# A change to a kernel

A Trainium2 kernel in raw Bass. Each change is traced through the code before it is run; then its result is given, and at the end why.

## The inputs

From the reference program:

~~~python
kernel_name = 'mk_xattn_ffn_d4_seqx_r8_46c2b9'
~~~

The reference program's inputs, by name, type and shape:

~~~text
x: float32 [32, 128, 128]
ctx_1024: float32 [32, 77, 128]
L0_xattn_Wq: float32 [128, 128]
L0_xattn_bq: float32 [128]
L0_xattn_Wk: float32 [128, 128]
L0_xattn_bk: float32 [128]
L0_xattn_Wv: float32 [128, 128]
L0_xattn_bv: float32 [128]
L0_xattn_Wo: float32 [128, 128]
L0_xattn_bo: float32 [128]
L0_ffn_Wq: float32 [128, 512]
L0_ffn_Wk: float32 [128, 512]
L0_ffn_Ws: float32 [128, 40]
L0_ffn_Wd: float32 [128, 40]
L0_ffn_Wv: float32 [5, 128, 64]
L0_ffn_Wo: float32 [5, 64, 128]
L1_xattn_Wq: float32 [128, 128]
L1_xattn_bq: float32 [128]
L1_xattn_Wk: float32 [128, 128]
L1_xattn_bk: float32 [128]
L1_xattn_Wv: float32 [128, 128]
L1_xattn_bv: float32 [128]
L1_xattn_Wo: float32 [128, 128]
L1_xattn_bo: float32 [128]
L1_ffn_attn_norm_w: float32 [128]
L1_ffn_ffn_norm_w: float32 [128]
L1_ffn_wq: float32 [128, 128]
L1_ffn_wk: float32 [32, 128]
L1_ffn_wv: float32 [32, 128]
L1_ffn_wo: float32 [128, 128]
L1_ffn_gate_w: float32 [8, 128]
L1_ffn_expert_w: float32 [8, 128, 128]
L2_ffn_clip_x: float32 [1]
L2_ffn_clip_down: float32 [1]
L2_ffn_w_gate: float32 [352, 128]
L2_ffn_w_up: float32 [352, 128]
L2_ffn_w_down: float32 [128, 352]
L3_xattn_Wq: float32 [128, 128]
L3_xattn_Wk: float32 [128, 128]
L3_xattn_Wv: float32 [128, 128]
L3_xattn_Wo: float32 [128, 128]
L3_ffn_w1: float32 [128, 512]
L3_ffn_b1: float32 [512]
L3_ffn_w2: float32 [512, 128]
L3_ffn_b2: float32 [128]
~~~

## The kernel

This version passes the check below. Parts that the changes do not touch are left out, as marked.

~~~python
import concourse.bass as bass
from concourse import mybir
from contextlib import ExitStack
FP32 = mybir.dt.float32
BF16 = mybir.dt.bfloat16
ACT = mybir.ActivationFunctionType
ALU = mybir.AluOpType
X, XY = mybir.AxisListType.X, mybir.AxisListType.XY
BATCH, TOK, CH, CTX = 32, 128, 128, 77
SEQS = 4
NG = BATCH // SEQS
W = SEQS * TOK
# ... lines 13 to 26 left out
NCTX = 2
AHEAD = 4
NCONST, NLATER = 11, 26
SLOT_ROW = (0, 2, 1, 3)
# ... lines 31 to 37 stand in the diff
        "eheahaeeeagcfeefacbehfhfbbgieeecibbhfihfgeibicffbihihicbgjdjjjkhdchlkgcddldlkhmhkeellemelfefileiiefl"
        "mefgeeiimmehihfefgnnfnfjnnjhjjnhkngnnkdnldnhdlhdlnknmlgnknlllmdmhilneheimamaeeaeiainbibffnegnenenini"
        "nhbihnfnfbbjcgjnjenjecehbhnffnbecgnbnfiifkhnclhckaaglaaddlkhddlmlhdkmilibliemleeemebimiefefibnecfnef"
        "enebjjgfnnjbfjnnhehcgnnkfnnbfhbhlngclnkmhbnlhngkcililcnkmhlalaahdamlidiidmddebbmieibeicnenbnfjfebnjn"
# ... lines 42 to 47 left out
    ("C", "tensor"):
# ... lines 49 to 73 left out
    ("B", "vector"):
        "bbbbbbbbbbbbbbbbbbbbbbbbbbbbbbbb",
    ("C", "vector"):
# ... lines 77 to 86 stand in the diff
        "aaaabaaaabaaddaaaddaaadadabddaddafdfdaddabddddfdfdddddbddfdddfdddbddfddddbfddddffddddbddddffdddddddd"
        "fddddfddff",
}
# ... lines 90 to 148 left out
class Count:
    def __init__(self):
        self.given, self.seen = {}, {}
    def give(self, sem):
        self.given[sem.name] = self.given.get(sem.name, 0) + 1
        return sem
    def next(self, sem):
        self.seen[sem.name] = self.seen.get(sem.name, 0) + 1
        return self.seen[sem.name]
    def last(self, sem):
        return self.given[sem.name]
class Item:
    def __init__(self, bank, full, drained, n):
        self.bank, self.full, self.drained, self.n = bank, full, drained, n
# ... lines 163 to 183 left out
def four_layers(nc, d, out, spill):
    ctx = ExitStack()
    with ctx:
        def sb(name, shape, dt=FP32):
            return ctx.enter_context(nc.sbuf_tensor(name, shape, dt))
        def sem(name):
# ... lines 190 to 195 stand in the diff
        diag = sb("diag", [128, SUBS, QUADS])
        subone = sb("subone", [128, SUBS])
        subscale = sb("subscale", [128, SUBS])
# ... lines 199 to 212 left out
        w1q, w1k, w1v, w1o = (sb(f"w1{n}", [128, 128]) for n in "qkvo")
        b1q, b1k, b1v = (sb(f"b1{n}", [128, 1]) for n in "qkv")
        b1o = sb("b1o", [128, 128])
# ... lines 216 to 235 left out
        arena = sb("arena", [128, ARENA])
        at = [0]
        def part(*shape):
# ... lines 239 to 242 left out
            assert at[0] <= ARENA, at[0]
# ... lines 244 to 251 left out
        S = Ring(pairs, [sem(f"s_full{i}") for i in range(2)], [sem(f"s_drained{i}") for i in range(2)])
        E = Ring(singles, [sem(f"e_full{i}") for i in range(4)], [sem(f"e_drained{i}") for i in range(4)])
        C = Count()
        class Norm:
            def __init__(self, name):
# ... lines 257 to 259 left out
                self.var, self.ready, self.n = sem(f"{name}_var"), sem(f"{name}_rstd_ready"), sem(f"{name}_n")
        xg = [part(SEQS, CH) for _ in range(NG)]
        resident = at[0]
        w0q, w0k, w0v, w0o, b0v, b0o = (part(128) for _ in range(6))
# ... lines 264 to 269 left out
        aT0 = part(W)
# ... lines 271 to 275 left out
        ln0, lnf, ln1, lng, lnm, ln2, lnq = (Norm(n) for n in ("ln0", "lnf", "ln1", "lng", "lnm", "ln2", "lnq"))
# ... lines 277 to 299 left out
        pT1, aT1 = nT1, q1
# ... lines 301 to 311 left out
        nm, nTm = part(SEQS, CH), part(W)
# ... lines 313 to 315 left out
        moe = part(CH, ME)
# ... lines 317 to 322 left out
        xn_place = resident + NG * SEQS * CTX + NG * SEQS * CH + 3 * BATCH * TOK
        xn = [arena[:, xn_place + i * W:xn_place + (i + 1) * W] for i in range(NG)]
        moe_last = arena[:, xn_place + NG * W:xn_place + NG * W + CH * ME].rearrange("p (c e) -> p c e", c=CH)
# ... lines 326 to 328 left out
        at[0] = resident
        kf3, v3 = part(NG, SEQS * CTX), part(NG, SEQS * CH)
# ... lines 331 to 333 left out
        at[0] = kept
# ... lines 335 to 337 left out
        hid, n4, nT4, aT3, n3 = part(4, W), part(SEQS, CH), part(W), part(W), part(SEQS, CH)
        assert layer2 <= xn_at and at[0] + 2 * SEQS * CH <= layer2_end, (layer2, xn_at, layer2_end)
# ... lines 340 to 343 left out
        x3 = xg
        hwork = part(3, W)
        ln3, ln4 = Norm("ln3"), Norm("ln4")
        dn = part(SEQS, CH)
# ... lines 348 to 355 left out
        sil = [e3[:, i, 0:W] for i in range(3)]
        x_in = [sem(f"x_in{i}") for i in range(NG)]
        ctx0_in, ctx_in = [sem(f"ctx0_in{i}") for i in range(2)], [sem(f"ctx_in{i}") for i in range(NCTX)]
# ... lines 359 to 368 stand in the diff
        x2_max, x2_p, g_h = sem("x2_max"), sem("x2_p"), sem("g_h")
        spilled = sem("spilled")
        w_ready, clip_exp = sem("w_ready"), sem("clip_exp")
        a_done, amax_ready, sx_ready = sem("a_done"), sem("amax_ready"), sem("sx_ready")
        xn_in = [sem(f"xn_in{i}") for i in range(NG - 1)]
        b_q = sem("b_q")
        centre_ready = sem("centre_ready")
        x3_sub, x3_vd, c_zeroed, b1q_ready = sem("x3_sub"), sem("x3_vd"), sem("c_zeroed"), sem("b1q_ready")
        ainv_ready = sem("ainv_ready")
        c_q, c_first, c_clip, c_xb, c_added = sem("c_q"), sem("c_first"), sem("c_clip"), sem("c_xb"), sem("c_added")
        y_stored = [sem(f"y_stored{i}") for i in range(2)]
# ... lines 380 to 383 left out
        def tokens(b):
            return slice(b * TOK, (b + 1) * TOK)
        def quad(g):
            return slice(32 * g, 32 * g + 32)
# ... lines 388 to 390 left out
        row = lambda v: v.rearrange("(a p) -> a p", a=1).broadcast_to([128, v.shape[0]])
        LOADS = {
            "x0": [(w, d["L0_xattn_W" + n]) for w, n in ((w0q, "q"), (w0k, "k"), (w0v, "v"), (w0o, "o"))]
            + [(b0q[:], col(d["L0_xattn_bq"])), (b0k[:], col(d["L0_xattn_bk"])),
               (b0v, row(d["L0_xattn_bv"])), (b0o, row(d["L0_xattn_bo"]))],
# ... lines 396 to 400 left out
            "x1": [(w[:], d["L1_xattn_W" + n]) for w, n in ((w1q, "q"), (w1k, "k"), (w1v, "v"), (w1o, "o"))]
            + [(b1q[:], col(d["L1_xattn_bq"])), (b1k[:], col(d["L1_xattn_bk"])), (b1v[:], col(d["L1_xattn_bv"])),
               (b1o[:], row(d["L1_xattn_bo"]))],
# ... lines 404 to 409 left out
            "b": [(clips[:, 0:1], d["L2_ffn_clip_x"].rearrange("(a p) -> a p", a=1).broadcast_to([128, 1])),
                  (clips[:, 1:2], d["L2_ffn_clip_down"].rearrange("(a p) -> a p", a=1).broadcast_to([128, 1]))]
# ... lines 412 to 421 left out
        CENTRED = [("x0", w0q, 128), ("f0", wsv[:], NV + 2 * NGATE), ("f0", wsq[:], SH * SHD), ("f0", wsk[:], SH * SHD),
                   ("x1", w1q[:], 128), ("f1", wgq[:], 128), ("f1", wgk[:], 128), ("f1", wgv[:], 32)]
        @block.tensor
        def _(pe):
# ... lines 426 to 429 left out
            def mask_blocks(o, pairs_of, blocks):
                for rows, k0, n, mask in blocks:
                    for p in pairs_of:
                        for i in range(2):
                            r = 2 * p + i
                            width = mask.shape[1]
                            ins = mm(by_slot(o[p].bank, i, rows, n)[:, :, k0:k0 + width], identb[quad(r), 32 * r:32 * r + rows.stop - rows.start],
                                     mask[quad(r)].unsqueeze(1).broadcast_to([32, SUBS, width]), start=False, stop=True)
                        if mask is blocks[-1][3]:
                            ins.then_inc(o[p].full, 1)
            def keys_after(keys):
                return [(quad(c), min(32 * c, keys - 1), keys, after[:, 0:max(keys - 32 * c, 1)]) for c in reversed(range(QUADS))]
# ... lines 442 to 454 left out
                for _ in range(int(FILL[step][k])):
                    mm(o.bank[:, 0:128], ident[:], ident[:], start=True, stop=True)
            def transpose4(o, src, rows=128, cols=128):
# ... lines 458 to 463 stand in the diff
                pe.wait_ge(o.drained, o.n)
                keep(o, "x0p0")
                pe.wait_ge(ctx0_in[g % 2], 16 * (g // 2 + 1))
                if g == 0:
                    pe.wait_ge(loaded["x0"], NLOAD["x0"])
                mm(o.bank[:, 0:SEQS * CTX], w0k, ctxT0[g % 2], start=True, stop=True).then_inc(o.full, 1)
                yield
                o = E.take("x0", g, "n")
                pe.wait_ge(o.drained, o.n)
                keep(o, "x0p1")
                pe.wait_ge(ln0.n, C.next(ln0.n))
                transpose4(o, n0).then_inc(o.full, 1)
                yield
                o = E.take("x0", g, "v")
                pe.wait_ge(o.drained, o.n)
                keep(o, "x0p2")
                for b in range(SEQS):
                    ins = mm(o.bank[0:CTX, tokens(b)], ctxT0[g % 2][:, b * CTX:(b + 1) * CTX], w0v, start=True, stop=True)
                ins.then_inc(o.full, 1)
                yield
                o = E.take("x0", g, "q")
                pe.wait_ge(o.drained, o.n)
                keep(o, "x0p3")
                n = E["x0", g, "n"]
# ... lines 488 to 492 left out
            def x0s(g):
                for b in range(SEQS):
                    for pairs_of in units("x0"):
                        yield
                        o = take_pairs("x0", g, pairs_of, lambda p: (2 * b + p,))
                        keep(o[pairs_of[0]], "x0s0")
                        if b == 0 and 0 in pairs_of:
                            k, q = E["x0", g, "k"], E["x0", g, "q"]
                            pe.wait_ge(k.drained, k.n + 1)
                            pe.wait_ge(q.drained, q.n + 1)
                        for j in range(SUBS):
                            for p in pairs_of:
                                for i in range(2):
                                    rows = quad(2 * p + i)
                                    ins = mm(o[p].bank[0:CTX, 512 * i + 128 * j:512 * i + 128 * j + 128], sub0[rows, b, j, :],
                                             q0[rows, tokens(b)], start=True, stop=True)
                                if j == SUBS - 1:
                                    ins.then_inc(o[p].full, 1)
            def x0v(g):
                for b in range(SEQS):
                    yield
                    o = E.take("x0", g, "av", b)
                    pe.wait_ge(o.drained, o.n)
                    keep(o, "x0v0")
                    pe.wait_ge(x0_v, C.next(x0_v))
                    for u in (2 * b, 2 * b + 1):
                        s = S["x0", g, u]
                        pe.wait_ge(s.drained, s.n + 1)
                    for j in range(SUBS):
                        for q in range(QUADS):
                            ins = mm(o.bank[quad(q), 0:TOK], vdiag0[0:CTX, b % 2, q, 32 * j:32 * j + 32],
                                     e0[0:CTX, (2 * SEQS * g + 2 * b + q // 2) % 3, (q % 2) * 512 + 128 * j:(q % 2) * 512 + 128 * j + 128],
                                     start=(j == 0), stop=(j == SUBS - 1))
                    ins.then_inc(o.full, 1)
                yield
# ... lines 528 to 538 stand in the diff
                o = E.take("f0", g, "n")
                pe.wait_ge(o.drained, o.n)
                keep(o, "f0p0")
                pe.wait_ge(lnf.n, C.next(lnf.n))
                transpose4(o, nf).then_inc(o.full, 1)
                for b in range(SEQS):
# ... lines 545 to 554 left out
                    mm(o.bank[:, 0:NV + 2 * NGATE], nTf[:, tokens(b)], wsv[:], start=True, stop=True).then_inc(o.full, 1)
            def f0s(g):
                for b in range(SEQS):
                    for w, name in ((wsq, "q"), (wsk, "k")):
# ... lines 559 to 568 left out
                        for t in range(4):
                            ins = mm(o.bank[:, tokens(t)], w[:, t * 128:(t + 1) * 128], nTf[:, tokens(b)], start=True, stop=True)
# ... lines 571 to 632 left out
            def x1(g):
# ... lines 634 to 638 left out
                if g == 0:
                    pe.wait_ge(loaded["x1"], NLOAD["x1"])
                mm(o.bank[:, 0:SEQS * CTX], w1k[:], ctxT[g % NCTX], start=True, stop=True).then_inc(o.full, 1)
                yield
                o = E.take("x1", g, "v")
                pe.wait_ge(o.drained, o.n)
                keep(o, "x11")
                for b in range(SEQS):
                    ins = mm(o.bank[0:CTX, tokens(b)], ctxT[g % NCTX][:, b * CTX:(b + 1) * CTX], w1v[:], start=True, stop=True)
                ins.then_inc(o.full, 1)
                yield
                o = E.take("x1", g, "n")
                pe.wait_ge(o.drained, o.n)
                keep(o, "x12")
                pe.wait_ge(ln1.n, C.next(ln1.n))
                transpose4(o, n1).then_inc(o.full, 1)
                yield
                o = E.take("x1", g, "q")
                pe.wait_ge(o.drained, o.n)
                keep(o, "x13")
                n = E["x1", g, "n"]
# ... lines 660 to 665 left out
                o = E.take("x1", g, "s")
                pe.wait_ge(o.drained, o.n)
                keep(o, "x14")
                for name in "kq":
                    c = E["x1", g, name]
                    pe.wait_ge(c.drained, c.n + 1)
                for b in range(SEQS):
                    ins = mm(o.bank[:, b * CTX:(b + 1) * CTX], q1[:, tokens(b)], kf1[:, b * CTX:(b + 1) * CTX], start=True, stop=True)
                ins.then_inc(o.full, 1)
                yield
                o = E.take("x1", g, "p")
                pe.wait_ge(o.drained, o.n)
                keep(o, "x15")
                pe.wait_ge(x1_p, C.next(x1_p))
                transpose4(o, work1, 128, CTX).then_inc(o.full, 1)
                yield
                o = E.take("x1", g, "a")
                pe.wait_ge(o.drained, o.n)
                keep(o, "x16")
                for name in "pv":
                    c = E["x1", g, name]
                    pe.wait_ge(c.drained, c.n + 1)
                for b in range(SEQS):
                    ins = mm(o.bank[:, tokens(b)], vg1[0:CTX, b, :], pT1[0:CTX, tokens(b)], start=True, stop=True)
                ins.then_inc(o.full, 1)
                yield
# ... lines 692 to 701 stand in the diff
                o = E.take("f1", g, "n")
                pe.wait_ge(o.drained, o.n)
                keep(o, "f1p0")
# ... lines 705 to 724 left out
                for b in range(SEQS):
                    ins = mm(o.bank[:, 32 * b:32 * b + 32], nTg[:, tokens(b)], wgv[:], start=True, stop=True)
                ins.then_inc(o.full, 1)
            def f1s(g):
                for b in range(SEQS):
                    for pairs_of in units("f1"):
# ... lines 731 to 739 left out
                        for v in range(2):
                            for p in pairs_of:
                                for i in range(2):
                                    rows = quad(2 * p + i)
                                    mm(o[p].bank[:, 512 * i + 256 * v:512 * i + 256 * v + 256], qg[rows, v, tokens(b)],
# ... lines 745 to 806 left out
            def m1(g):
# ... lines 808 to 842 left out
                transpose4(o, xg[g]).then_inc(o.full, 1)
# ... lines 844 to 1103 left out
            merge(ORDER["C", "tensor"], {"a": down, "b": x3p, "c": x3s, "d": x3t, "e": x3v, "f": f3})
        @block.scalar
        def _(act):
# ... lines 1107 to 1117 left out
            def x0p(g):
# ... lines 1119 to 1126 left out
                for j in range(SUBS):
                    ins = copy(sub0[:, :, j, :], o.bank[:, 0:SEQS * CTX].rearrange("p (b t) -> p b t", b=SEQS),
                               bias=b0ks[:, j:j + 1], scale=subscale[:, j:j + 1])
# ... lines 1130 to 1135 left out
                if g == 0:
                    act.wait_ge(loaded["x0"], NLOAD["x0"])
# ... lines 1138 to 1142 left out
                copy(q0, o.bank[:, 0:W], bias=b0q[:]).then_inc(o.drained, 1)
            def x0s(g):
                for u in range(2 * SEQS):
                    yield
                    act.wait_ge(x0_max, C.next(x0_max))
# ... lines 1148 to 1151 left out
                    for i in range(8):
                        ins = act.activation(e0[0:CTX, (2 * SEQS * g + u) % 3, tokens(i)], o.bank[0:CTX, tokens(i)], ACT.Exp,
                                             bias=negmax0[0:CTX, u, i:i + 1], accum_out=zsum0[0:CTX, u, i:i + 1])
                    ins.then_inc(o.drained, 1)
                    if u % 2:
                        act.drain().then_inc(C.give(x0_sums), 1)
            def x0v(g):
                for b in range(SEQS):
# ... lines 1160 to 1162 left out
                    copy(aT0[:, tokens(b)], o.bank[:, 0:TOK]).then_inc(o.drained, 1)
# ... lines 1164 to 1197 left out
            def f0t(g):
                for b in range(SEQS):
# ... lines 1200 to 1207 left out
                    for i in range(SH):
                        ins = act.activation(pF[:, tokens(i)], o.bank[:, tokens(i)], ACT.Exp,
                                             bias=negF[:, b % 2, i:i + 1], accum_out=zF[:, b, i:i + 1])
# ... lines 1211 to 1238 left out
            def x1(g):
                yield
                if g == 0:
                    act.wait_ge(loaded["x1"], NLOAD["x1"])
                o = E["x1", g, "k"]
                act.wait_ge(o.full, o.n)
                copy(kf1, o.bank[:, 0:SEQS * CTX], bias=b1k[:]).then_inc(o.drained, 1)
# ... lines 1246 to 1254 left out
                copy(q1, o.bank[:, 0:W], bias=b1qs[:], scale=float(CH) ** -0.5).then_inc(o.drained, 1)
                yield
                act.wait_ge(x1_max, C.next(x1_max))
# ... lines 1258 to 1268 left out
                copy(aT1, o.bank[:, 0:W], bias=b1v[:]).then_inc(o.drained, 1)
            def f1p(g):
# ... lines 1271 to 1274 left out
                apply_norm(lng, hres[g % 2], xg[g], lng.rstd, lng.shift).then_inc(C.give(g_h), 1)
# ... lines 1276 to 1314 left out
            def m1(g):
# ... lines 1316 to 1364 left out
                apply_norm(lnq, n2, xg[g], lnq.rstd, lnq.shift).then_inc(C.give(lnq.n), 1)
# ... lines 1366 to 1437 left out
            def x3p(g):
# ... lines 1439 to 1442 left out
                for j in range(SUBS):
                    ins = copy(sub3[g % 2][:, :, j, :], kf3[:, g, :].rearrange("p (b t) -> p b t", b=SEQS),
                               bias=onerow[:, SLOT_ROW[j]:SLOT_ROW[j] + 1], scale=subscale[:, SLOT_HEAD[j]:SLOT_HEAD[j] + 1])
# ... lines 1446 to 1470 left out
            def f3(g):
# ... lines 1472 to 1475 left out
                for t in range(0, 4, 2):
# ... lines 1477 to 1479 left out
                    act.activation(hid[:, t, :], o.bank[:, 0:W], ACT.Relu, bias=b31[:, t:t + 1]).then_inc(o.drained, 1)
            merge(ORDER["C", "scalar"], {"a": down, "b": x3p, "d": x3t, "f": f3})
        @block.vector
        def _(dve):
# ... lines 1484 to 1499 left out
            def add_to_x(o, x):
                dve.wait_ge(o.full, o.n)
                tt(x, by_seq(o.bank), x, ALU.add).then_inc(o.drained, 1)
            def x0p(g):
                x = xg[g]
                yield
                dve.wait_ge(x_in[g], 16)
                stats(ln0, x).then_inc(C.give(ln0.var), 1)
                if g == 0:
                    dve.wait_ge(consts, NCONST)
                    dve.wait_ge(loaded["x0"], NLOAD["x0"])
                    tt(b0ks[:], subscale[:], b0k[:].broadcast_to([128, SUBS]), ALU.mult).then_inc(b0ks_ready, 1)
                yield
                o = E["x0", g, "v"]
                dve.wait_ge(o.full, o.n)
                if g:
                    dve.wait_ge(x0_v, SEQS * g)
                tt(vg0[0:CTX], by_seq(o.bank)[0:CTX], b0v[0:CTX].unsqueeze(1).broadcast_to([CTX, SEQS, CH]), ALU.add)\
                    .then_inc(o.drained, 1)
            def x0s(g):
                for u in range(2 * SEQS):
                    yield
                    o = S["x0", g, u]
                    dve.wait_ge(o.full, o.n)
                    reduce(negmax0[0:CTX, u, :], o.bank[0:CTX, :].rearrange("p (i t) -> p i t", i=8), ALU.max, negate=True)\
                        .then_inc(C.give(x0_max), 1)
            def x0v(g):
                for b in range(SEQS):
                    yield
                    dve.wait_ge(x0_sums, C.next(x0_sums))
                    dve.reciprocal(rz0[0:CTX, b, :], zsum0[0:CTX, 2 * b:2 * b + 2, :].rearrange("p u i -> p (u i)"))\
                        .then_inc(C.give(dve_step), 1)
                    if b >= 2 or g:
                        v = E["x0", g, "av", b - 2] if b >= 2 else E["x0", g - 1, "av", SEQS + b - 2]
                        dve.wait_ge(v.full, v.n)
                    if b == 0:
                        v = E["x0", g, "v"]
                        dve.wait_ge(v.drained, v.n + 1)
                    dve.wait_ge(dve_step, C.last(dve_step))
                    tt(vdiag0[0:CTX, b % 2].rearrange("p q (j c) -> p q j c", j=SUBS)[:, :, :, 0:HDIM],
                       vg0[0:CTX, b, :].rearrange("p (q j d) -> p q j d", q=QUADS, j=SUBS),
# ... lines 1541 to 1547 stand in the diff
                def view(t):
                    return t.rearrange("p (b s e) -> p b s e", b=SEQS, e=n_)
                first, t1, t2 = (view(tsel[:, i * size:(i + 1) * size]) for i in range(3))
                m = tm[:, 0, 0:SEQS * segs].rearrange("p (b s) -> p b s", b=SEQS)
                r = tm[:, 1, 0:SEQS * segs].rearrange("p (b s) -> p b s", b=SEQS)
                def wide(v):
                    return v.unsqueeze(3).broadcast_to([128, SEQS, segs, n_])
                src = logits
                for i in range(2):
# ... lines 1557 to 1570 left out
                    if i == 0:
                        ts(t2, first, -BIG, None, ALU.mult).then_inc(C.give(dve_step), 1)
                        dve.wait_ge(dve_step, C.last(dve_step))
                        tt(t2, t2, logits, ALU.add).then_inc(C.give(dve_step), 1)
                        dve.wait_ge(dve_step, C.last(dve_step))
                        src = t2
                tt(mask, first, t1, ALU.add).then_inc(C.give(dve_step), 1)
                dve.wait_ge(dve_step, C.last(dve_step))
            def f0p(g):
                x = xg[g]
                yield
                o = E["x0", g, "o"]
# ... lines 1583 to 1593 left out
                yield from top2(gates[g % 2], xvs[:, :, NV:].rearrange("p b (s e) -> p b s e", e=SE),
                                rank5[:].unsqueeze(1).unsqueeze(1).broadcast_to([128, SEQS, 2 * SH, SE]), tselF, tmF, 2 * SH, SE, logits_ready)
                yield
                dve.wait_ge(f0_sig, C.next(f0_sig))
                ts(gexp, gexp, 1.0, None, ALU.add).then_inc(C.give(dve_step), 1)
# ... lines 1599 to 1612 left out
            def f0o(g):
                def head_wide(v):
                    return v.unsqueeze(2).broadcast_to([128, SH, SHD])
                for b in range(SEQS):
# ... lines 1617 to 1639 left out
                    tt(oprod[:, :, 0:256], oprod[:, :, 0:256], oprod[:, :, 256:512], ALU.add).then_inc(C.give(dve_step), 1)
                    dve.wait_ge(dve_step, C.last(dve_step))
                    yield
                    tt(oprod[:, :, 0:128], oprod[:, :, 0:128], oprod[:, :, 128:256], ALU.add).then_inc(C.give(dve_step), 1)
# ... lines 1644 to 1647 left out
                    tt(ys[:, b % 2, 0:NV].rearrange("p (e k) -> p e k", e=SE), oprod[:, :, 0:64], oprod[:, :, 64:128], ALU.add)\
# ... lines 1649 to 1652 left out
                    tt(xg[g][:, b, :], o.bank[:, 0:CH], xg[g][:, b, :], ALU.add).then_inc(o.drained, 1)
            def x1(g):
                x = xg[g]
                yield
                o = E["x1", g, "v"]
# ... lines 1658 to 1663 left out
                stats(ln1, x).then_inc(C.give(ln1.var), 1)
                yield
                o = E["x1", g, "s"]
                dve.wait_ge(o.full, o.n)
                scores = o.bank[:, 0:SEQS * CTX].rearrange("p (b s) -> p b s", b=SEQS)
                for r in range(TOPK // 8):
# ... lines 1670 to 1678 left out
                    if r == 0:
                        ts(neg1, top8[:, :, 0, 0], -1.0, None, ALU.mult).then_inc(C.give(x1_max), 1)
# ... lines 1681 to 1686 left out
                reduce(z1, work1, ALU.add).then_inc(C.give(dve_step), 1)
                dve.wait_ge(dve_step, C.last(dve_step))
                dve.reciprocal(z1, z1).then_inc(C.give(dve_step), 1)
# ... lines 1690 to 1696 stand in the diff
                yield
                o = E["x1", g, "o"]
                dve.wait_ge(o.drained, o.n + 1)
# ... lines 1700 to 1724 left out
            def f1t(g):
                for b in range(SEQS):
# ... lines 1727 to 1736 left out
                    tt(qmG[:, b % 2], o.bank[:, 0:256].rearrange("p (v c) -> p v c", v=2), qg[:, :, tokens(b)], ALU.add)\
                        .then_inc(o.drained, 1)
            def f1v(g):
# ... lines 1740 to 1754 left out
                tt(hres[g % 2], by_seq(o.bank), hres[g % 2], ALU.add).then_inc(o.drained, 1)
            def m1(g):
# ... lines 1757 to 1764 left out
                tt(lnm.mv[:, :, 1], lnm.mv[:, :, 1], msq, ALU.add).then_inc(C.give(lnm.var), 1)
# ... lines 1766 to 1774 left out
                tt(clog, clog, cmax.unsqueeze(2).broadcast_to([128, SEQS, ME]), ALU.subtract).then_inc(C.give(m_c), 1)
# ... lines 1776 to 1780 left out
                reduce(cmax, two, ALU.add).then_inc(C.give(dve_step), 1)
# ... lines 1782 to 1787 left out
                tt(comb, two, cmax.unsqueeze(2).broadcast_to([128, SEQS, ME]), ALU.mult).then_inc(C.give(m_comb), 1)
                for b in range(SEQS):
# ... lines 1790 to 1793 left out
                    reduce(nm[:, b, :], moe_of(g, b), ALU.add).then_inc(C.give(m_used), 1)
                yield
                dve.wait_ge(m_used, C.last(m_used))
                tt(x, x, nm, ALU.add).then_inc(C.give(m_x), 1)
# ... lines 1798 to 1809 left out
                reduce(z2, p2, ALU.add).then_inc(C.give(dve_step), 1)
# ... lines 1811 to 1813 left out
                tt(work2, p2, z2.unsqueeze(2).broadcast_to([128, SEQS, CTX]), ALU.mult).then_inc(C.give(x2_p), 1)
# ... lines 1815 to 1817 left out
                tt(x, by_seq(o.bank), x, ALU.add).then_inc(o.drained, 1)
# ... lines 1819 to 1824 left out
            def quantise(dst, src, inverse, w):
                ts(w, src, inverse, ROUND, ALU.mult, ALU.add).then_inc(C.give(dve_step), 1)
# ... lines 1827 to 1877 left out
            ts(sigm[:], clipe[:], 1.0, None, ALU.add).then_inc(C.give(dve_step), 1)
# ... lines 1879 to 1915 left out
            def down(g):
# ... lines 1917 to 1930 left out
                tt(dn, by_seq(o.bank), dscaleB[:].unsqueeze(1).broadcast_to([128, SEQS, CH]), ALU.mult).then_inc(o.drained, 1)
                dve.wait_ge(o.drained, o.n + 1)
                tt(x, x, dn, ALU.add).then_inc(c_added, 1)
# ... lines 1934 to 1976 left out
            def x3v(g):
                for b in range(SEQS):
# ... lines 1979 to 1986 left out
                    tt(aT3[:, tokens(b)], o.bank[:, 0:128], rz3[:, b % 2, :], ALU.mult).then_inc(o.drained, 1)
                yield
                add_to_x(E["x3", g, "o"], x3[g])
            def f3(g):
# ... lines 1991 to 1997 left out
                for t in (1, 3):
# ... lines 1999 to 2001 left out
                    ts(hid[:, t, :], o.bank[:, 0:W], b31[:, t:t + 1], 0.0, ALU.add, ALU.max).then_inc(o.drained, 1)
# ... lines 2003 to 2006 left out
                tt(x, by_seq(o.bank), x, ALU.add).then_inc(o.drained, 1)
            merge(ORDER["C", "vector"], {"a": down, "b": x3p, "c": x3s, "d": x3t, "e": x3v, "f": f3})
        @block.gpsimd
        def _(pool):
# ... lines 2011 to 2027 left out
            done(pool.tensor_tensor(subone[:], subone[:], subscale[:], ALU.add))
            done(pool.tensor_scalar(subscale[:], subone[:], float(HDIM) ** -0.5, None, ALU.mult))
            assert k[0] == NCONST, k[0]
            def constants(g):
                n = [0]
                def then(ins):
                    n[0] += 1
                    ins.then_inc(later, 1)
                    pool.wait_ge(later, n[0])
# ... lines 2037 to 2039 left out
                then(pool.iota(rank5[:], pattern=[[-1, SE]], base=SE, channel_multiplier=0, allow_small_or_imprecise_dtypes=True))
                then(pool.memset(ys, 0.0))
                yield
                then(pool.tensor_copy(identb[:], ident[:]))
                then(pool.memset(blockrow[:], 0.0))
                for q in range(1, QUADS):
                    then(pool.affine_select(out=blockrow[:], in_=blockrow[:], compare_op=ALU.is_ge, fill=32.0 * q, base=32 * q - 1,
# ... lines 2047 to 2049 left out
                then(pool.iota(ahead, pattern=[[-1, TOK]], base=0, channel_multiplier=1, allow_small_or_imprecise_dtypes=True))
                then(pool.tensor_scalar(ahead, ahead, blockrow[:], 0.0, ALU.subtract, ALU.is_ge))
                then(pool.tensor_scalar(after[:], ahead, 1.0, BIG, ALU.subtract, ALU.mult))
                then(pool.iota(ahead, pattern=[[1, TOK]], base=-96, channel_multiplier=-1, allow_small_or_imprecise_dtypes=True))
                then(pool.tensor_scalar(ahead, ahead, blockrow[:], 0.0, ALU.add, ALU.is_ge))
                then(pool.tensor_scalar(before[:], ahead, 1.0, BIG, ALU.subtract, ALU.mult))
                yield
                then(pool.memset(onerow[:], 0.0))
                for q in range(QUADS):
                    then(pool.affine_select(out=onerow[:], in_=onerow[:], compare_op=ALU.not_equal, fill=1.0, base=-32 * q,
                                            pattern=[[-8, SUBS]], channel_multiplier=1))
                for v in range(2):
                    then(pool.tensor_tensor(half[:, v:v + 1], subone[:, 1 - v:2 - v], subone[:, 3 - v:4 - v], ALU.add))
                yield
                then(pool.memset(onesd[:], 0.0))
                then(pool.memset(onesd[:, 24:32], 1.0))
                then(pool.iota(rank8[:], pattern=[[-1, ME]], base=ME, channel_multiplier=0, allow_small_or_imprecise_dtypes=True))
                yield
                then(pool.memset(vpad, 0.0))
                then(pool.memset(minusround, -ROUND))
                then(pool.memset(nmG, 0.0))
                assert n[0] == NLATER, n[0]
            def rsqrt(dst, src, eps):
                pool.tensor_scalar(dst, src, eps, None, ALU.add).then_inc(C.give(pool_step), 1)
                pool.wait_ge(pool_step, C.last(pool_step))
                return pool.tensor_tensor(dst, dst, minushalf[:, 0:dst.shape[1]], ALU.pow)
            def mask_later(e):
# ... lines 2077 to 2082 stand in the diff
                pool.wait_ge(ln.var, C.next(ln.var))
                return rsqrt(ln.rstd, ln.mv[:, :, 1], eps)
            def norm(ln, eps):
                use = C.next(ln.var)
# ... lines 2087 to 2090 left out
                rsqrt(ln.rstd, ln.mv[:, :, 1], eps).then_inc(C.give(pool_step), 1)
                pool.wait_ge(pool_step, C.last(pool_step))
                pool.tensor_tensor(ln.shift, ln.shift, ln.rstd, ALU.mult).then_inc(C.give(ln.ready), 1)
            def x0p(g):
                yield
                spread(ln0, LN_EPS).then_inc(C.give(pool_step), 1)
                pool.wait_ge(pool_step, C.last(pool_step))
                if g:
# ... lines 2099 to 2110 stand in the diff
                pool.wait_ge(pool_step, C.last(pool_step))
                if g:
                    pool.wait_ge(f0_gate, g)
                scaled(lnf, nf, xg[g]).then_inc(C.give(lnf.n), 1)
            def f0g(g):
                for b in range(SEQS):
                    for ex in range(SE):
# ... lines 2118 to 2125 left out
                        pool.tensor_tensor(into, xvs[:, b, ex * SHD:(ex + 1) * SHD].unsqueeze(1).broadcast_to([128, SH, SHD]),
                                           gates[g % 2][:, b, 0:SH, ex].unsqueeze(2).broadcast_to([128, SH, SHD]),
                                           ALU.mult).then_inc(C.give(pool_step), 1)
                        pool.wait_ge(pool_step, C.last(pool_step))
                        if ex:
                            ins = pool.tensor_tensor(dst, dst, into, ALU.add)
                            if ex < SE - 1:
                                ins.then_inc(C.give(pool_step), 1)
                                pool.wait_ge(pool_step, C.last(pool_step))
                            else:
                                ins.then_inc(C.give(f0_vg), 1)
            def f0o(g):
                for b in range(SEQS):
                    for ex in POOL_OUT:
# ... lines 2140 to 2145 left out
                        ins = pool.tensor_tensor(oprod[:, ex, :].rearrange("p (h k) -> p h k", h=SH), av,
                                                 gates[g % 2][:, b, SH:, ex].unsqueeze(2).broadcast_to([128, SH, SHD]), ALU.mult)
                    ins.then_inc(C.give(f0_op), 1)
            def x1(g):
                yield
                spread(ln1, LN_EPS).then_inc(C.give(pool_step), 1)
                pool.wait_ge(pool_step, C.last(pool_step))
                if g:
# ... lines 2154 to 2166 stand in the diff
                if g:
                    pool.wait_ge(g_h, g)
                    pool.wait_ge(lng.n, g)
                pool.tensor_scalar(lng.shift, lng.mv[:, :, 0], -1.0, None, ALU.mult)
                pool.tensor_scalar(lng.rstd, lng.mv[:, :, 1], LN_EPS, None, ALU.add)
                pool.tensor_scalar(lng.both, lng.mv[:, :, 1], 1.0 + RMS_EPS, RMS_EPS * LN_EPS, ALU.mult, ALU.add)\
                    .then_inc(C.give(pool_step), 1)
                pool.wait_ge(pool_step, C.last(pool_step))
                pool.tensor_tensor(lng.rstd2, lng.rstd2, minushalf[:], ALU.pow).then_inc(C.give(pool_step), 1)
                pool.wait_ge(pool_step, C.last(pool_step))
# ... lines 2177 to 2180 left out
                pool.tensor_tensor(ng, xg[g], lng.both.unsqueeze(2).broadcast_to([128, SEQS, CH]), ALU.mult)\
# ... lines 2182 to 2188 left out
            def m1(g):
                yield
                spread(lnm, RMS_EPS).then_inc(C.give(pool_step), 1)
                pool.wait_ge(pool_step, C.last(pool_step))
# ... lines 2193 to 2197 left out
            merge(ORDER["A", "gpsimd"], {"a": x0p, "d": f0p, "g": f0g, "h": f0o, "i": x1, "j": f1p, "n": m1, "w": constants}
# ... lines 2199 to 2202 left out
            def quant2(g):
# ... lines 2204 to 2211 left out
                pool.tensor_scalar(qwork, xn[g], ainv[:, 0:1], ROUND, ALU.mult, ALU.add).then_inc(C.give(pool_step), 1)
                pool.wait_ge(pool_step, C.last(pool_step))
                pool.tensor_scalar(qwork, qwork, ROUND + QMAX, ROUND - QMAX - 1.0, ALU.min, ALU.max).then_inc(C.give(pool_step), 1)
                pool.wait_ge(pool_step, C.last(pool_step))
                pool.tensor_scalar(xqs[g % 2], qwork, ROUND, None, ALU.subtract).then_inc(C.give(b_q), 1)
# ... lines 2217 to 2221 left out
            def down(g):
                for t, (r0, m) in enumerate(ITILES):
# ... lines 2224 to 2233 left out
                    pool.tensor_scalar(w, h_all[0:m, t, g * W:(g + 1) * W], ainv[0:m, 1:2], ROUND, ALU.mult, ALU.add)\
                        .then_inc(C.give(pool_step), 1)
                    pool.wait_ge(pool_step, C.last(pool_step))
                    pool.tensor_scalar(w, w, ROUND + QMAX, ROUND - QMAX - 1.0, ALU.min, ALU.max).then_inc(C.give(c_clip), 1)
            def x3p(g):
                yield
                spread(ln3, LN_EPS).then_inc(C.give(pool_step), 1)
                pool.wait_ge(pool_step, C.last(pool_step))
# ... lines 2242 to 2251 left out
            def f3(g):
                yield
                spread(ln4, LN_EPS).then_inc(C.give(pool_step), 1)
                pool.wait_ge(pool_step, C.last(pool_step))
# ... lines 2256 to 2264 left out
                pool.tensor_tensor(x, x, b32.unsqueeze(1).broadcast_to([128, SEQS, CH]), ALU.add).then_inc(C.give(c_xb), 1)
            merge(ORDER["C", "gpsimd"], {"a": down, "b": x3p, "f": f3} | ({"d": x3t} if "x3" in POOL_MASK else {}))
        @block.sync
        def _(sp):
            def seqs(t, g):
                return t[g * SEQS:(g + 1) * SEQS].rearrange("b t c -> t b c")
            def load_x(g):
                sp.dma_start(xg[g], seqs(d["x"], g)).then_inc(x_in[g], 16)
# ... lines 2273 to 2360 left out
~~~

## The check

Each version is built for the chip and then run in the instruction-level simulator with its race detector on. The run must end, and the outputs must be finite and agree with the reference within bounds. A version can fail by a data race, a semaphore race, a deadlock, NaN or inf, wrong values, a read of memory that it has not written, or a refusal by the build. The simulator fills memory that was never written with NaN and refuses most reads of bytes that still belong to an earlier tile.

## Change 1, to the kernel above

~~~diff
--- before.py
+++ after.py
@@ -31,7 +31,7 @@
 SLOT_HEAD = (1, 3, 0, 2)
 WIDE = ("f1", "x3")
 POOL_MASK = ("x3",)
-ARENA = 47464
+ARENA = 47164
 ORDER = {
     ("A", "tensor"):
         "wawwwaiiaabbwbwwwwwwwbcbbcbbcaacacabdbbddddecbbeeecbeffbeeebcffaeeageaacffechbhfbgbbfcbhchdbgddbbdcd"
@@ -77,10 +77,9 @@
         "aaababbbccaccddcceadccebccdcceaaccdebedfccaedccbefccdeffdcceaefcdcbdcceefdccfbedfcceefdccedbbccffcdc"
         "eedfcceedfccdbeccfedccbefcfcdebedfebdccfccfedefdcccceefccdbedccfdeccfedfcceefdccedfdfeefeeffff",
     ("A", "gpsimd"):
-        "wwwwwaaaadagggagggghhggggggghhdgaggghghghhgggggwighhggigggggghhgggjadhhggghhiaagggggghhiggggngjgdhgg"
-        "hgggghhgnghhniingggggghgghggggjgggghhgagnghhanghdhaiaigngggjggghghggggghhggggggghnhhnhdiianjgggagggg"
-        "ghhgggngggghhngggdgghhhhigggggggghhgggigjhhdgggngggghghhghnggggngnhhgiigggggghhgggjghnhgggnhhiinjnnn"
-        "nn",
+        "wwwwwaaadaggggggghhggggggghhdgaggghghghhgggggwighhggigggggghhgggjdhhggghhiagggggghhggggngjgdhgghgggg"
+        "hhgnghhningggggghgghggggjgggghhgagnghhnghdhaigngggjggghghggggghhggggggghnhhnhdianjgggggggghhgggngggg"
+        "hhngggdgghhhhigggggggghhggggjhhdgggngggghghhghnggggngnhhgigggggghhgggjghnhgggnhhinjnnnnn",
     ("B", "gpsimd"):
         "aaaaaaaa",
     ("C", "gpsimd"):
@@ -190,6 +189,8 @@
             return ctx.enter_context(nc.semaphore(name))
         ident = sb("ident", [128, 128])
         identb = sb("identb", [128, 128], BF16)
+        share = sb("share", [96, 128], BF16)
+        bias3 = {name: sb(f"bias3_{name}", [96, 128], BF16) for name in ("x0", "x1")}
         after = sb("after", [128, TOK], BF16)
         before = sb("before", [128, TOK], BF16)
         blockrow = sb("blockrow", [128, 1])
@@ -359,10 +360,11 @@
         loaded = {name: sem(f"loaded_{name}") for name in ("x0", "f0", "x1", "f1", "b", "kv", "c")}
         consts, later, b0ks_ready = sem("consts"), sem("later"), sem("b0ks_ready")
         pool_step, dve_step = sem("pool_step"), sem("dve_step")
-        x0_xb, x0_max, x0_sums, x0_v = sem("x0_xb"), sem("x0_max"), sem("x0_sums"), sem("x0_v")
+        x0_max, x0_sums, x0_v = sem("x0_max"), sem("x0_sums"), sem("x0_v")
+        bias_ready = {name: sem(f"bias_ready_{name}") for name in ("x0", "x1")}
         f0_sig, f0_gate, f0_vg, f0_max, f0_sums = sem("f0_sig"), sem("f0_gate"), sem("f0_vg"), sem("f0_max"), sem("f0_sums")
         f0_og, f0_op, f0_ys, f0_av = sem("f0_og"), sem("f0_op"), sem("f0_ys"), sem("f0_av")
-        x1_xb, x1_max, x1_p = sem("x1_xb"), sem("x1_max"), sem("x1_p")
+        x1_max, x1_p = sem("x1_max"), sem("x1_p")
         f1_masked, x3_masked = sem("f1_masked"), sem("x3_masked")
         m_x, m_c, m_exp, m_comb, m_used, m_amax = (sem("m_x"), sem("m_c"), sem("m_exp"), sem("m_comb"),
                                                    sem("m_used"), sem("m_amax"))
@@ -458,6 +460,11 @@
                 for b in range(SEQS):
                     ins = pe.transpose(o.bank[0:cols, b * rows:(b + 1) * rows], src[:, b, :], ident[0:rows, 0:rows])
                 return ins
+            def add_bias(o, name, g):
+                if g == 0:
+                    pe.wait_ge(bias_ready[name], 1)
+                mm(o.bank[:, 0:W].rearrange("p (b c) -> p b c", b=SEQS), share[:],
+                   bias3[name][:].unsqueeze(1).broadcast_to([96, SEQS, CH]), start=True, stop=False)
             def x0p(g):
                 yield
                 o = E.take("x0", g, "k")
@@ -528,11 +535,12 @@
                 o = E.take("x0", g, "o")
                 pe.wait_ge(o.drained, o.n)
                 keep(o, "x0v1")
+                add_bias(o, "x0", g)
                 for b in range(SEQS):
                     v = E["x0", g, "av", b]
                     pe.wait_ge(v.drained, v.n + 1)
                 for b in range(SEQS):
-                    ins = mm(o.bank[:, tokens(b)], aT0[:, tokens(b)], w0o, start=True, stop=True)
+                    ins = mm(o.bank[:, tokens(b)], aT0[:, tokens(b)], w0o, start=False, stop=(b == SEQS - 1))
                 ins.then_inc(o.full, 1)
             def f0p(g):
                 yield
@@ -692,10 +700,11 @@
                 o = E.take("x1", g, "o")
                 pe.wait_ge(o.drained, o.n)
                 keep(o, "x17")
+                add_bias(o, "x1", g)
                 a = E["x1", g, "a"]
                 pe.wait_ge(a.drained, a.n + 1)
                 for b in range(SEQS):
-                    ins = mm(o.bank[:, tokens(b)], aT1[:, tokens(b)], w1o[:], start=True, stop=True)
+                    ins = mm(o.bank[:, tokens(b)], aT1[:, tokens(b)], w1o[:], start=False, stop=(b == SEQS - 1))
                 ins.then_inc(o.full, 1)
             def f1p(g):
                 yield
@@ -1541,7 +1550,6 @@
                        rz0[0:CTX, b, :].rearrange("p (q j) -> p q j", q=QUADS).unsqueeze(3)
                        .broadcast_to([CTX, QUADS, SUBS, HDIM]), ALU.mult).then_inc(C.give(x0_v), 1)
                 yield
-                dve.wait_ge(x0_xb, C.next(x0_xb))
                 add_to_x(E["x0", g, "o"], xg[g])
             def top2(mask, logits, rank, tsel, tm, segs, n_, operands_ready=None):
                 size = SEQS * segs * n_
@@ -1690,7 +1698,6 @@
                 dve.wait_ge(dve_step, C.last(dve_step))
                 tt(work1, work1, z1.unsqueeze(2).broadcast_to([128, SEQS, CTX]), ALU.mult).then_inc(C.give(x1_p), 1)
                 yield
-                dve.wait_ge(x1_xb, C.next(x1_xb))
                 add_to_x(E["x1", g, "o"], x)
             def f1p(g):
                 x, h = xg[g], hres[g % 2]
@@ -2077,6 +2084,16 @@
                 e = e.rearrange("p (h q) -> p h q", h=8)
                 return pool.affine_select(out=e, in_=e, compare_op=ALU.is_ge, fill=0.0, base=0, pattern=[[0, 8], [1, 128]],
                                           channel_multiplier=-1)
+            def in_three(parts, bias):
+                def then(ins):
+                    ins.then_inc(C.give(pool_step), 1)
+                    pool.wait_ge(pool_step, C.last(pool_step))
+                then(pool.tensor_copy(parts[:], bias[0:96, :]))
+                for r in (1, 2):
+                    then(pool.tensor_tensor(bias[quad(r), :], bias[quad(r), :], parts[quad(r), :], ALU.subtract))
+                    then(pool.tensor_copy(parts[quad(r), :], bias[quad(r), :]))
+                then(pool.tensor_tensor(bias[quad(2), :], bias[quad(2), :], parts[quad(2), :], ALU.subtract))
+                return pool.tensor_copy(parts[quad(2), :], bias[quad(2), :])
             def scaled(ln, dst, src):
                 return pool.tensor_tensor(dst, src, ln.rstd.unsqueeze(2).broadcast_to([128, SEQS, CH]), ALU.mult)
             def spread(ln, eps):
@@ -2099,12 +2116,12 @@
                     n = E["x0", g - 1, "n"]
                     pool.wait_ge(n.full, n.n)
                 scaled(ln0, n0, xg[g]).then_inc(C.give(ln0.n), 1)
-                yield
                 if g == 0:
+                    yield
                     pool.wait_ge(loaded["x0"], NLOAD["x0"])
-                pool.wait_ge(ln0.n, g + 1)
-                x = xg[g]
-                pool.tensor_tensor(x, x, b0o.unsqueeze(1).broadcast_to([128, SEQS, CH]), ALU.add).then_inc(C.give(x0_xb), 1)
+                    pool.memset(share[:], 1.0 / 32)
+                    in_three(bias3["x0"], b0o).then_inc(bias_ready["x0"], 1)
+                    pool.wait_ge(bias_ready["x0"], 1)
             def f0p(g):
                 yield
                 spread(lnf, LN_EPS).then_inc(C.give(pool_step), 1)
@@ -2154,13 +2171,12 @@
                     before = E["x1", g - 1, "o"]
                     pool.wait_ge(before.full, before.n)
                 scaled(ln1, n1, xg[g]).then_inc(C.give(ln1.n), 1)
-                yield
                 if g == 0:
+                    yield
                     pool.wait_ge(loaded["x1"], NLOAD["x1"])
                     pool.tensor_scalar(b1qs[:], b1q[:], float(CH) ** -0.5, None, ALU.mult).then_inc(b1q_ready, 1)
-                pool.wait_ge(ln1.n, g + 1)
-                x = xg[g]
-                pool.tensor_tensor(x, x, b1o[:].unsqueeze(1).broadcast_to([128, SEQS, CH]), ALU.add).then_inc(C.give(x1_xb), 1)
+                    in_three(bias3["x1"], b1o).then_inc(bias_ready["x1"], 1)
+                    pool.wait_ge(bias_ready["x1"], 1)
             def f1p(g):
                 yield
                 pool.wait_ge(lng.var, C.next(lng.var))
~~~

### Trace

**Step 1. The hunks in order.**
- `ARENA` goes from 47464 to 47164 fp32 columns.
- `ORDER["A","gpsimd"]` is rewritten with fewer `a` and `i`.
- New SBUF: `share` [96,128] bf16 and two `bias3` tensors [96,128] bf16.
- Semaphores `x0_xb` and `x1_xb` go; `bias_ready` for x0 and x1 comes.
- PE gets `add_bias`. The x0 "o" and x1 "o" steps call it, then use `start=False` and `stop=(b == SEQS - 1)`.
- DVE loses its waits on `x0_xb` and `x1_xb` before `add_to_x`.
- Pool gets `in_three`.
- Pool x0p and x1 lose the per-group bias add and the waits on `ln0.n` and `ln1.n`. Their second step exists only for g = 0.

**Step 2. Space.** The arena gives back 300 × 4 = 1200 bytes per partition. The new tensors take 3 × 128 × 2 = 768 bytes. The total shrinks by 432 bytes, so the SBUF sum cannot newly overflow. The other bound is `assert at[0] <= ARENA`. Of the printed places, `xn_place` is 4096 + 8·308 + 8·512 + 3·4096 = 22944 if `resident` is 4096. With `NG * W` and `CH * ME` after it, that ends far below 47164. The peak parts are left out, so that assertion cannot be added up. Semaphores: two out, two in.

**Step 3. Step counts on Pool.** x0p now yields twice at g = 0 and once for g = 1..7, which makes 9. The new string has `a` at "aaa", "da", "dga", "ia" (6 in line one), then "gag", "hai", "dian" (3 in line two): 9. x1 likewise needs 9. The `i` are "wig", "gig", "hhia", then "ning", "haig", "dian", then "hhig", "nhhgig", "hhinj": 9. The start `wwwwwaaada` runs x0p g0 first, g0 second, g1, f0p g0, x0p g2. That is the old order with the dropped steps removed. The counts agree.

**Step 4. Arithmetic of `in_three`.** `b0o` holds the bias in every partition (`row(...)` broadcasts to 128). `parts` first becomes bf16(b) on 96 partitions.
- r = 1: quadrant 1 gets b − hi in `bias`, then `parts` holds mid.
- r = 2: quadrant 2 gets b − hi, then `parts` holds mid.
- The last pair subtracts mid in quadrant 2, and `parts` holds low.

`share` is 1/32, exact in bf16. Column c of the product is (32·hi + 32·mid + 32·low)/32 = b to about 24 bits. Each output row m gets the same sum, as a bias across channels needs. The result matches the old addition.

**Step 5. Is `in_three` ordered, and legal?** Every instruction but the last goes through `then`, which waits for `pool_step`. Operands start at partitions 0, 32 and 64, all in SBUF. No PSUM operand appears on Pool. The input of the first copy comes after `pool.wait_ge(loaded["x0"], NLOAD["x0"])`, or the x1 wait. The code overwrites `b0o` and `b1o`; their only printed reader, the old bias add, is gone.

**Step 6. Does anything order `share` before PE reads it?** `pool.memset(share[:], 1.0 / 32)` carries no increment. `bias_ready["x0"]` rises at the end of a later Pool instruction. The Trainium skill on GPSIMD says each core begins instruction N+1 only after its share of N, and completion needs all eight cores. Each core has therefore finished its part of the memset before the later instruction can complete. Several waits on `pool_step` also come between. x1 comes after x0 on PE in group 0's dependency chain, so `share` is ready there too.

**Step 7. The matmul operands.** `share` is K = 96, M = 128. The moving operand is [96, 4, 128] with a step of 0 over b, 512 columns. Output is 128 × 512 fp32, exactly one 2 KiB bank. Both operands are bf16. Adding a bf16 product and an fp32 product in one bank already happens in `mask_blocks`, which adds `identb` products onto scores.

**Step 8. Accumulation flags.** `start=True` on the bias matmul clears the bits over the bank and all four quadrants, then writes and sets all 512 columns. The four `start=False` matmuls cover 0:128 up to 384:512 and each adds once. The Trainium skill on PSUM says the last flag has no observable effect, so stop only at b = 3 loses nothing on the chip. Any `keep` fillers would write the same bank earlier on PE, and the later `start=True` overwrites them. All of it follows `pe.wait_ge(o.drained, o.n)`. `o.full` hangs on the last matmul, and matmuls complete in program order, so DVE sees a full bank.

**Step 9. Can DVE now overwrite `xg[g]` while Pool's `scaled` reads it?** The removed `x0_xb` used to carry this order. Now `add_to_x` waits for `o.full` of x0 "o". PE passed `pe.wait_ge(ln0.n, C.next(ln0.n))` for the same g before its transposes, much earlier in program order. `ln0.n` is raised by `scaled` itself, so the read is finished. For x1 the same chain runs through `pe.wait_ge(ln1.n, ...)`, the q and s steps, and "o". Closed in both layers.

**Step 10. The removed Pool waits on `ln0.n` and `ln1.n`.** They also kept `scaled(g)` ahead of the next `spread` writing `ln.rstd`. In x0, g0 to g1 has the `in_three` waits between. From g1 to g2 stands f0p with its `pool_step` wait, and later pairs have `g` steps, which wait for later `pool_step` values. A later Pool instruction's completion covers `scaled`. Every x1 pair also has `g` steps between, and each core reads and writes only its own partitions.

**Step 11. DVE `stats` for g+1 overwriting `ln0.mv`.** DVE's x0p(g) second step waits for x0 "v" full, which PE issues after the `ln0.n` wait, so `spread(g)` has read `mv`. In x1 the wait for "s" full does the same. Neither used the removed semaphores.

**Step 12. Can the new PE waits close a cycle?** x0, g = 0: the second Pool step needs only the x0 load, for which PE already waits at its own start. x1, g = 0: PE waits for `bias_ready["x1"]` at "o", while Pool before its second `i` passes `g` and `h` steps that may need PE. The same Pool step gives `b1q_ready`, the signal for `b1qs`, which ACT uses to write `q1`. PE's "s" step already needs q drained. ACT's exact wait is in left-out lines, but its use of `b1qs` is printed. After `b1qs`, `in_three` waits only for Pool's own increments. No new cycle appears.

**Step 13. Weighing.** No fault is found. The riskiest new access is DVE's write of `xg[g]` without `x0_xb`, closed by PE's `ln0.n` wait ahead of `o.full`. Remaining doubt lies in the unseen arena peak against 47164, and in how the simulator treats a group stopped only on its last 128 columns. The forecast is that this version should pass.

Verdict before the run: it passes the check (chance of passing: 87 in 100).

### Result

The version passed the check. It also gave the right result on a Trainium2 chip.

## Why change 1 passed

A near version failed with a data race:

~~~text
RaceCondition: Serialization hazard (Pool instruction with Q7 core 0 reading SBUF partitions 64-79 then Pool instruction with Q7 core 4 reading SBUF partitions 64-79): the earlier instruction is Pool instruction #50 and engine Pool is only synchronized with Pool instructions through #49 when the current instruction issues; two Q7 cores both reading, or both writing, the same 16 SBUF partitions at the same time can corrupt data and hang the Pool engine (seen on trn2 hardware). Make the Pool engine wait for the earlier instruction's completion before it issues the current one.
Earlier instruction:
[cut]
~~~

From that version to this one:

~~~diff
--- before.py
+++ after.py
@@ -541,5 +541,5 @@
                     pe.wait_ge(v.drained, v.n + 1)
                 for b in range(SEQS):
-                    ins = mm(o.bank[:, tokens(b)], aT0[:, tokens(b)], w0o, start=False, stop=True)
+                    ins = mm(o.bank[:, tokens(b)], aT0[:, tokens(b)], w0o, start=False, stop=(b == SEQS - 1))
                 ins.then_inc(o.full, 1)
             def f0p(g):
@@ -705,5 +705,5 @@
                 pe.wait_ge(a.drained, a.n + 1)
                 for b in range(SEQS):
-                    ins = mm(o.bank[:, tokens(b)], aT1[:, tokens(b)], w1o[:], start=False, stop=True)
+                    ins = mm(o.bank[:, tokens(b)], aT1[:, tokens(b)], w1o[:], start=False, stop=(b == SEQS - 1))
                 ins.then_inc(o.full, 1)
             def f1p(g):
@@ -2122,4 +2122,5 @@
                     pool.memset(share[:], 1.0 / 32)
                     in_three(bias3["x0"], b0o).then_inc(bias_ready["x0"], 1)
+                    pool.wait_ge(bias_ready["x0"], 1)
             def f0p(g):
                 yield
@@ -2176,4 +2177,5 @@
                     pool.tensor_scalar(b1qs[:], b1q[:], float(CH) ** -0.5, None, ALU.mult).then_inc(b1q_ready, 1)
                     in_three(bias3["x1"], b1o).then_inc(bias_ready["x1"], 1)
+                    pool.wait_ge(bias_ready["x1"], 1)
             def f1p(g):
                 yield
~~~

The change brings Pool instructions that start at partition 64. The last one in `in_three` is `pool.tensor_copy(parts[quad(2), :], bias[quad(2), :])`. Q7 cores are counted from the operand's start partition, so core 0 serves 64-79 there. In the next Pool instruction that starts at partition 0, core 4 serves 64-79. Cores do not wait for one another between instructions, so both can read those partitions at once.

Inside the helper, `then` waits on `pool_step` after every instruction except that last one. The caller closes it with `pool.wait_ge(bias_ready["x0"], 1)`, and with the same wait for x1. Each follows the increment on the copy itself, so Pool issues nothing more until all eight cores are done.

The near version lacked both waits. Its message names core 0, then core 4, both reading 64-79, with Pool synchronized only through #49 when #50 was the earlier instruction. Likely #50 is the final x0 copy, and the later one is the start of group 1's `spread(ln0, LN_EPS)`, the next `a` in `wwwwwaaada`. The x1 site has the same shape; its failure was not run. The rule comes from the message, which names core 0 and core 4 on the same partitions 64-79. The two `stop` edits do not bear on this message.

The trace in hindsight. The forecast was right, but the trace never raised the hazard that the near version hit. Step 10 is false: "each core reads and writes only its own partitions". In the `quad(1)` and `quad(2)` instructions core 0 serves 32-47 and 64-79, which cores 2 and 4 serve in an operand starting at 0. Step 5 noted that every instruction "but the last" is waited for and stopped there; the two new waits on `bias_ready` were never tied to that last copy. Step 9 correctly closed the `xg[g]` write, and step 3's counts of 9 hold. The result settles the arena bound left open in step 2 and the single `stop` on the last matmul. Step 12 relied partly on ACT's left-out wait.

To carry over. When a change adds Pool compute instructions starting at partition 32 or 64, recount the Q7 cores from that start and check for a completion wait before the next Pool instruction with another start, including after a helper's last instruction.
